# A change to a kernel

A Trainium2 kernel in raw Bass. Each change is traced through the code before it is run; then its result is given, and at the end why.

## The inputs

From the reference program:

~~~python
kernel_name = 'mk_flamingo_gated_d1_seqx_r2_9a6f6f'
~~~

The reference program's inputs, by name, type and shape:

~~~text
x: float32 [4, 1024, 1024]
ctx_1024: float32 [4, 1024, 512]
g_xattn: float32 [1]
g_ffn: float32 [1]
L0_xattn_in_proj_w: float32 [1024, 512]
L0_xattn_conv_w: float32 [1024, 1, 4]
L0_xattn_conv_b: float32 [1024]
L0_xattn_x_proj_w: float32 [64, 1024]
L0_xattn_dt_proj_w: float32 [1024, 32]
L0_xattn_dt_proj_b: float32 [1024]
L0_xattn_A_log: float32 [1024, 16]
L0_xattn_D: float32 [1024]
L0_ffn_router_w: float32 [1024, 16]
L0_ffn_router_b: float32 [16]
L0_ffn_expert_w: float32 [1024, 1024]
L0_ffn_expert_b: float32 [1024]
~~~

## The kernel

This version passes the check below. Parts that the changes do not touch are left out, as marked.

~~~python
from contextlib import ExitStack
import numpy as np
import concourse.bass as bass
from concourse import mybir
ALU = mybir.AluOpType
ACT = mybir.ActivationFunctionType
AX = mybir.AxisListType
F32 = mybir.dt.float32
U32 = mybir.dt.uint32
BF16 = mybir.dt.bfloat16
P = 128
B, L, D = 4, 1024, 1024
DM = 512
KC = DM // P
E = D // P
NS = 16
R = 32
TAPS = 4
HB = 2
T = L // HB
TT = T // P
NC = B * HB
NX = 16
TOPK = B * L // NX
# ... lines 25 to 27 left out
G = E * GQ
QN = 2
QG = NS // QN
NQ = 4
QW = NS // NQ
NG = E * QG
NU = E * NS
NST = 8
NDB = 3
BITS = 30
HALO = TAPS - 1
# ... lines 39 to 50 left out
NP = NG // 2
CM_SLOT = [2 * i + 2 for i in range(NP)]
# ... lines 53 to 69 left out
STEP_SLOT = [s + k for s in UNIT_SLOT for k in (0, 1, 1, 2, 3, 3, 4, 5)]
UO_SLOT = [s + 7 for s in UNIT_SLOT]
NROWS = (B - 1) * E // 2
# ... lines 73 to 82 stand in the diff
    tasks = [(j, k) for j, k in at([s + late_by for s in IN_SLOT], g, h) if k > 1]
    if h == 0:
        tasks += [(j, 1) for j, s in enumerate(IN_FIRST) if s + late_by == g - G]
    return tasks
def n(h, K, k):
    return min(h * K + k, NC * K)
def wait(eng, sem, value):
    if value > 0:
        eng.wait_ge(sem, value)
def n_made(groups, h, g):
    return n(h, len(groups), sum(k <= g for k in groups))
def bank_of(h, k):
    return (h * NU + k) % NDB
def mamba_moe(nc, x, ctxT, g_xattn, g_ffn, winT, conv_w, conv_b, xpT, dtpT, dt_b, a_log, dvec,
              router_w, router_b, expert_w, expert_b, consts, row_masks, out):
    with ExitStack() as ctx:
# ... lines 99 to 102 left out
        def sem(name):
            return ctx.enter_context(nc.semaphore(name))
        bc_dram = nc.dram_tensor("bc_scratch", [NC + 1, 2 * NS, T], F32, kind="Internal").ap()
        x2_dram = nc.dram_tensor("x2_scratch", [NC, P, TT, D], F32, kind="Internal").ap()
        prod_dram = nc.dram_tensor("product_scratch", [NC, P, TT, D], F32, kind="Internal").ap()
# ... lines 108 to 116 left out
        rw = sb("rw", [P, E, NX])
        rb = sb("rb", [1, NX])
# ... lines 119 to 127 left out
        ctx_sb = sb("ctx_sb", [P, KC, T])
        xt = sb("xt", [P, TT, D // 2])
        sz = sb("sz", [P, E // 2, T])
# ... lines 131 to 135 left out
        dtub = sb("dtub", [P, 2, T])
        dtu = [dtub[:, i] for i in range(2)]
        szT = [sb(f"szT{i}", [P, T]) for i in range(2)]
        xpr = sb("xpr", [2 * R, T])
        pairs = [sb(f"states{i}", [P, 2 * QN, T]) for i in range(2)]
# ... lines 141 to 144 left out
        stg = sb("stg", [P, T])
# ... lines 146 to 157 left out
        lg = sb("lg", [P, TT, NX])
# ... lines 159 to 165 left out
        small = sb("small", [P, 16])
        bits = sb("bits", [P, 4], U32)
        bbc = sb("bbc", [P, NS, T])
        cbc = sb("cbc", [P, NS, T])
        pairs += [sb(f"states{i}", [P, 2 * QN, T]) for i in range(2, NST // 2)]
        states = [t[:, QN * i:QN * (i + 1), :] for t in pairs for i in range(2)]
        pDec = [bank(f"pDec{i}") for i in range(NDB)]
        pU = bank("pU")
        pY = bank("pY")
        pA = bank("pA")
        pD = bank("pD")
        pM = bank("pM")
# ... lines 178 to 189 left out
        s_bq = [sem(f"b{q}_in") for q in range(NQ)]
        s_cq = [sem(f"c{q}_in") for q in range(NQ)]
        s_x2w = sem("x2_written")
# ... lines 193 to 201 left out
        s_lga = sem("logits_on_chip")
# ... lines 203 to 208 left out
        s_xfT = sem("xfT_ready")
# ... lines 210 to 217 left out
        s_scan = sem("scan_done")
        s_carry = sem("carry_saved")
        s_y = sem("y_ready")
# ... lines 221 to 233 left out
        s_sm = sem("softmax_steps")
        s_sto = sem("scores_ready")
# ... lines 236 to 241 stand in the diff
        s_off = sem("count_compared")
# ... lines 243 to 248 stand in the diff
        s_wres = sem("expert_weights_in")
        s_moe = sem("product_steps")
        s_pe = sem("product_on_chip")
# ... lines 252 to 257 stand in the diff
        block = ctx.enter_context(nc.Block())
        NW = 11
        EXP = "exp_and_others"
        def spread(t2):
            return t2[:].rearrange("p (a t) -> p a t", a=1).broadcast_to([P, QN, T])
# ... lines 263 to 265 left out
        stage = [*tiles_of(xt), *places[0], *places[1], *tiles_of(pairs[3])]
        stage += [x for i in range(NROWS) for x in places[i % 2]]
        x_rows = x.rearrange("(b h) t d -> b (h t) d", h=HB)
        def eT(e):
            return slice(e * P, (e + 1) * P)
        ebias = steps[:].rearrange("p a t -> p (a t)")
        masks = pairs[1][:, 3, :][:, 0:2 * P + NC]
        same_expert = masks[:, 0:P]
        earlier = masks[:, P:2 * P]
        seg_of = masks[:, 2 * P:2 * P + NC]
        x_last = [xt, ctx_sb]
        wres = bbc[:].rearrange("p s t -> p (s t)").rearrange("p (k d) -> p k d", k=E)
        product_end = {LATE: [None, None, xr[0][:], xr[1][:]],
                       LAST: tiles_of(wk)[:2] + [winb[:].rearrange("p i k t -> p (i k t)"), dtub[:].rearrange("p i t -> p (i t)")]}
        p_turn = [pD, pA, pDec[0], pDec[1]]
        p_end = [pM, pDec[2], pDec[0], pDec[1]]
        units_end = [(LATE, i) for i in range(SLOTTED, 2 * TT)] + [(LAST, i) for i in range(2 * TT)]
        back = [x for t in (cbc, pairs[2], pairs[3], u[0], sz) for x in tiles_of(t)]
        pr, x2b = back[0::2], back[1::2]
        srt, junk, gtm, eqm, cum, sele, ones = (pairs[i // 4][:, i % 4, :] for i in range(7))
        @block.sync
        def _(sp):
            def w(dst, src):
                sp.dma_start(dst, src).then_inc(s_w, 16)
# ... lines 290 to 295 left out
            def store_x2(h, part):
                if h < NC - 1:
                    wait(sp, s_x2, n(h, E, (part + 1) * (E // 2)))
                    sp.dma_start(x2_dram[h, :, :, part * 512:(part + 1) * 512], xt[:]).then_inc(s_x2w, 16)
# ... lines 300 to 302 left out
            def load_gate(h, part):
                wait(sp, s_szp, n(h, E, 2 * (part - 1)) if h or part else 0)
                src = x_rows[h // HB].rearrange("(e p) d -> p e d", p=P)[
                    :, 2 * part:2 * (part + 1), h % HB * T:(h % HB + 1) * T]
                place = part % 2 * 2
                sp.dma_start(sz[:, place:place + 2, :], src).then_inc(s_zx[part % 2], 16)
# ... lines 309 to 317 left out
            def load_x(h, part):
# ... lines 319 to 322 left out
                else:
                    wait(sp, s_x2w, n(h, 32, 16 * part))
                sp.dma_start(x_last[part if h == NC - 1 else 0][:], x[h].rearrange("(t p) d -> p t d", p=P)[
                    :, :, part * 512:(part + 1) * 512]).then_inc(s_x, 16)
            def load_xr(h, t):
                if h == NC - 1:
                    return
                if t == 0:
                    wait(sp, s_x2w, n(h, 32, 32))
# ... lines 332 to 335 left out
                sp.dma_start(xr[t % 2][:], x2_dram[h, :, t, :]).then_inc(s_xr[t % 2], 16)
            def load_step(h, i):
                if h < LATE or (h == LATE and i < SLOTTED * E):
# ... lines 339 to 341 left out
                    wait(sp, s_moe, c - NRING + 1)
                    sp.dma_start(wk[:, c % NRING, :], expert_w[k * P:(k + 1) * P, hh * 512:(hh + 1) * 512]) \
                        .then_inc(s_wk[c % NRING], 16)
            def store_unit(h, i):
                if h < NC - 1:
                    wait(sp, s_pe, n(h, 2 * TT, i + 1))
                    sp.dma_start(prod_dram[h, :, i // 2, i % 2 * 512:(i % 2 + 1) * 512], stg[:]).then_inc(s_pw, 16)
# ... lines 349 to 356 left out
            def load_b(h, q):
                wait(sp, s_scan, n(h - 1, NU, NS * (E - 1) + QW * q + QN + 1))
                broadcast(bbc[:, QW * q:QW * (q + 1), :], h, QW * q).then_inc(s_bq[q], 16)
            def load_c(h, q):
                wait(sp, s_hc, n(h, NP, q + 1 - NQ))
                broadcast(cbc[:, QW * q:QW * (q + 1), :], h, NS + QW * q).then_inc(s_cq[q], 16)
# ... lines 363 to 375 left out
            def side(h, g):
                if h == 0 and g == 0:
                    load_rows(0)
                    load_rows(1)
                for i, k in at(ROW_SLOT, g, h):
                    if k == 0 and i % 4 == 3 and i // 4 + 2 < NROWS:
                        load_rows(i // 4 + 2)
                for i, k in at(WIN_SLOT, g, h):
                    if k > 1:
                        load_win(k, i)
                if h == 0 and g in WIN_FIRST:
                    load_win(1, WIN_FIRST.index(g))
                for i, k in at(DTW_SLOT, g, h):
                    load_dtp(k, i)
                if h == 0 and g == 2:
                    load_gate(0, 0)
                for i, k in at(GATE_SLOT, g, h):
                    load_gate(k, i)
                for i, k in at(STX_SLOT, g, h):
                    store_x2(k, i)
                for i, k in at(LX_SLOT, g, h):
                    load_x(k, i)
                for i, k in at(XR_SLOT, g, h):
                    load_xr(k, i)
                for i, k in at(CTX_SLOT, g, h):
                    load_ctx(k)
                for i, k in at(WK_SLOT, g, h):
                    load_step(k, i)
                for i, k in at(UW_SLOT, g, h):
                    store_unit(k, i)
                for i, k in at(STB_SLOT, g, h):
                    store_bc(k)
                for i, k in at(LB_SLOT, g, h):
                    load_b(k, i)
                for i, k in at(LC_SLOT, g, h):
                    load_c(k, i)
            def half(h, slots=G):
                for g in range(slots):
                    side(h, g)
# ... lines 415 to 418 left out
            for dst, src in ((cw, conv_w), (cb, conv_b), (dtb, dt_b), (dv, dvec), (xp, xpT), (al, a_log),
                             (rw, router_w)):
                w(dst if dst is al else dst[:], src)
# ... lines 422 to 437 left out
            load_b(0, 2)
            load_c(0, 1)
# ... lines 440 to 457 stand in the diff
            sp.dma_start(masks, row_masks).then_inc(s_mask, 16)
# ... lines 459 to 469 stand in the diff
        @block.tensor
        def _(pe):
            def inproj(h, j, gates):
# ... lines 473 to 479 left out
                for part in range(KC):
                    mm = pe.matmul(pA[:], win[j % 2][:, part, :], ctx_sb[:, part, :],
                                   start=(part == 0), stop=(part == KC - 1))
                mm.then_inc(s_in, 1)
            def xproj(h, part, gates):
# ... lines 485 to 487 left out
                for e in range(part * 2, part * 2 + 2):
                    mm = pe.matmul(pA[0:2 * R, :], xp[:, e, :], u[h % 2][:, e, :], start=(e == 0), stop=(e == E - 1))
                if part == 3:
                    mm.then_inc(s_xp, 1)
            def dtproj(h, e):
                wait(pe, s_low, n(h, 1, 1))
                wait(pe, s_dtp[e % 2], n(h, 16 * E // 2, 16 * (e // 2 + 1)))
                wait(pe, s_sp, n(h, E, e))
# ... lines 496 to 502 stand in the diff
                    for t in range(TT):
                        mm = pe.matmul(pY[:, eT(t)], u[h % 2][:, e, eT(t)], ddiag[:], start=(t == 0), stop=False)
                    mm.then_inc(s_skip, 1)
                for i in range(QN):
                    for t in range(TT):
                        mm = pe.matmul(pY[:, eT(t)], states[g % NST][:, i, eT(t)], ident, start=False,
                                       stop=(q == QG - 1 and i == QN - 1 and t == TT - 1), is_transpose=True)
                mm.then_inc(s_ns, 1)
            def turn_gate(h, e, taps, lows):
# ... lines 512 to 515 left out
                for t in range(TT):
                    mm = pe.transpose(pA[:, eT(t)], sz[:, e % (E // 2), eT(t)], ident)
                mm.then_inc(s_szp, 1)
            def turn_xf(h, f, steps_read, logits_before):
# ... lines 520 to 522 left out
                wait(pe, s_lga, logits_before)
                wait(pe, s_xfT, n(h, 2 * TT, f))
                for k in range(4):
                    mm = pe.transpose(pD[:, eT(k)], xr[t % 2][:, eT(4 * (f % 2) + k)], ident)
                mm.then_inc(s_xfp, 1)
            def turn_end(h, f):
                t = f // 2
                pe.wait_ge(s_xf, n(h, TT, t + 1))
                if h == LATE:
                    pe.wait_ge(s_sp, n(NC, E, 0))
                    pe.wait_ge(s_szs, n(NC, E, 0))
                    pe.wait_ge(s_xfT, n(h, 2 * TT, 6))
                    pe.wait_ge(s_lga, n(h, TT, 2))
                elif f < 2:
                    pe.wait_ge(s_scan, n(NC, NU, 0))
                elif f < 4:
                    pe.wait_ge(s_xfT, n(LAST, 2 * TT, 0))
                elif f % 2:
                    pe.wait_ge(s_xfTv, f // 2 - 1)
                else:
                    pe.wait_ge(s_xfT, n(LAST, 2 * TT, f // 2 - 1))
                bank = p_turn[(f - 6 if h == LATE else f + 2) % 4]
                for k in range(4):
                    mm = pe.transpose(bank[:, eT(k)], xr[t % 2][:, eT(4 * (f % 2) + k)], ident)
# ... lines 547 to 559 stand in the diff
                    for k in range(4):
# ... lines 561 to 568 stand in the diff
                wait(pe, s_xfT, n(h, 2 * TT, 2 * t + 2))
                wait(pe, s_sp, steps_read)
                pe.matmul(pD[:, 0:NX], one[:], rb[:], start=True, stop=False)
                for f in range(2):
                    piece = piece_of(h, 2 * t + f)
                    for k in range(4):
                        mm = pe.matmul(pD[:, 0:NX], piece[:, k, :], rw[:, 4 * f + k, :],
                                       start=False, stop=(f == 1 and k == 3))
                mm.then_inc(s_lgm, 1)
            def product_step(h, i):
                unit, k = divmod(i, E)
                t, hh = divmod(unit, 2)
                c = n(h, 2 * TT * E, i)
                if k == 0:
                    wait(pe, s_pe, n(h, 2 * TT, unit))
                if k % 4 == 0:
                    wait(pe, s_xfT, n(h, 2 * TT, 2 * t + k // 4 + 1))
                wait(pe, s_wk[c % NRING], 16 * (c // NRING + 1))
                pe.matmul(pM[:], piece_of(h, 2 * t + k // 4)[:, k % 4, :], wk[:, c % NRING, :],
                          start=(k == 0), stop=(k == E - 1)).then_inc(s_moe, 1)
            def product_end_step(j):
                unit, k = divmod(j, E)
                h, i = units_end[unit]
# ... lines 592 to 597 stand in the diff
                          wres[:, k, hh * 512:(hh + 1) * 512], start=(k == 0), stop=(k == E - 1)).then_inc(s_moe, 1)
            def latest(slots, g):
                when, i, k = max(((s % G) if (s % G) <= g else (s % G) - G, i, s // G + (0 if (s % G) <= g else 1))
                                 for i, s in enumerate(slots))
                return i, k
            def side(h, g):
                e, ke = latest(SZT_SLOT, g)
                gates = n(h - ke, E, e + 1)
                for j, k in at_in(0, h, g):
                    inproj(k, j, gates)
                for i, k in at(XP_SLOT, g, h):
                    xproj(k, i, gates)
                for e, k in at(DTP_SLOT, g, h):
                    f, kf = latest(XFP_SLOT, g)
                    wait(pe, s_xfT, n(h - kf, 2 * TT, f + 1))
                    dtproj(k, e)
                late(h, g)
# ... lines 615 to 619 left out
            def late(h, g):
# ... lines 621 to 631 left out
                for i, k in at(STEP_SLOT, g, h):
                    if k < LATE or (k == LATE and i < SLOTTED * E):
                        product_step(k, i)
            def half(h, slots=G):
                for g in range(slots):
                    side(h, g)
            for j in range(E):
                pe.wait_ge(s_wf[j], 16)
                for part in range(KC):
                    if j == 0:
                        pe.wait_ge(s_cf[part] if part < KC - 1 else s_ctx, 16)
                    mm = pe.matmul(pIn[j][:], win_first[j][:, part, :], ctx_sb[:, part, :],
                                   start=(part == 0), stop=(part == KC - 1))
                mm.then_inc(s_in, 1)
            pe.wait_ge(s_w, 16 * NW)
            pe.wait_ge(s_c, 6)
            for e in range(E):
                pe.wait_ge(s_uf, e + 1)
                mm = pe.matmul(pIn[0][0:2 * R, :], xp[:, e, :], u[0][:, e, :], start=(e == 0), stop=(e == E - 1))
            mm.then_inc(s_xp, 1)
            dtproj(0, 0)
            dtproj(0, 1)
# ... lines 654 to 668 stand in the diff
            pe.wait_ge(s_mask, 16)
            pe.wait_ge(s_x2, n(NC, E, 0))
# ... lines 671 to 688 stand in the diff
            def xin_ready(h, j, bank=pA):
                wait(act, s_in, n(h, E, j + 1))
                wait(act, s_skip, n(h - 2, E, j + 1))
                if h % HB == 0:
                    nc.scalar.copy(halo[:, j, :], bank[:, T - HALO:T])
# ... lines 694 to 706 left out
            def softplus(h, e):
                wait(act, s_dtm, n(h, E, e + 1))
                wait(act, s_dt, n(h, E, e - 1))
                wait(act, s_dec, n(h, NU, NS * (e - 1)))
                nc.scalar.activation(dt[e % 2], pD[:], ACT.Softplus, bias=dtb[:, e:e + 1]).then_inc(s_sp, 1)
            def dtu_copy(h, e):
                wait(act, s_dt, n(h, E, e + 1))
                wait(act, s_bmd, n_made(DVE_GROUPS, h, QG * e - 1))
                nc.scalar.copy(pU[:], dtu[e % 2][:]).then_inc(s_dcp, 1)
            def decays(h, g):
# ... lines 717 to 719 left out
                for i in range(GN):
                    k = g * GN + i
                    wait(act, s_scan, n(h, NU, k - NDB + 1))
                    nc.scalar.activation(pDec[bank_of(h, k)][:], dt[e % 2], ACT.Exp, scale=an[:, k:k + 1]).then_inc(s_dec, 1)
# ... lines 724 to 726 left out
            def gate_out(h, e):
                wait(act, s_szp, n(h, E, e + 1))
                wait(act, s_y, n(h, E, e - 1))
                if h == 0 and e == 1:
                    act.wait_ge(s_ln1b, 1)
                nc.scalar.copy(szT[(e + 1) % 2][:], pA[:]).then_inc(s_szs, 1)
            def row_mean(h, t):
                k = n(h, 3 * TT, 3 * t)
                wait(act, s_xr[t % 2], n(h, 16 * TT // 2, 16 * (t // 2 + 1)))
                nc.scalar.activation(unread[:], xr[t % 2][:], ACT.Copy, accum_out=sums[:, 0, t:t + 1]).then_inc(s_bn, 1)
                act.wait_ge(s_bn, k + 1)
                nc.scalar.activation(nm2[:, t:t + 1], sums[:, 0, t:t + 1], ACT.Copy, scale=-1.0 / D).then_inc(s_bn, 1)
            def row_variance(h, t):
                act.wait_ge(s_bn, n(h, 3 * TT, 3 * t) + 2)
                nc.scalar.activation(unread[:], xr[t % 2][:], ACT.Square, bias=nm2[:, t:t + 1],
                                     accum_out=sums[:, 1, t:t + 1]).then_inc(s_sq, 1)
# ... lines 743 to 745 left out
            def norm_x2(h, t):
                wait(act, s_rs2, n(h, TT, t + 1))
                bias, scale = nb2[:, t:t + 1], rs2[:, t:t + 1]
                if h == LAST:
                    act.wait_ge(s_xfp, n(h, 2 * TT, 2 * (t - 1)))
                    for part in range(2):
                        z = nc.scalar.activation(xr[t % 2][:, part * 512:(part + 1) * 512], x_last[part][:, t, :], ACT.Identity,
                                                 bias=bias, scale=scale)
                else:
                    z = nc.scalar.activation(xr[t % 2][:], xr[t % 2][:], ACT.Identity, bias=bias, scale=scale)
# ... lines 756 to 761 stand in the diff
                wait(act, s_moe, (2 * t0 + 1) * E + 4 * (f0 + 1))
                nc.scalar.copy(xfT[:, p % NPIECE].rearrange("p k t -> p (k t)"), pD[:]).then_inc(s_xfT, 1)
            def xfT_late(f):
                act.wait_ge(s_xfp, n(LATE, 2 * TT, f + 1))
                act.wait_ge(s_bmp, n(NC, len(POOL_GROUPS), 0))
                nc.scalar.copy(dtub[:, f - 6], p_turn[f - 6][:]).then_inc(s_xfT, 1)
            def xfT_last(f):
                act.wait_ge(s_xfp, n(LAST, 2 * TT, f + 1))
                if f == 0:
                    act.wait_ge(s_skip, n(NC, E, 0))
                nc.scalar.copy(u[1][:, f, :], p_turn[(f + 2) % 4][:]).then_inc(s_xfT, 1)
            def unit_out(h, i):
                done = n(h, 2 * TT, i)
                wait(act, s_moe, E * (done + 1))
                wait(act, s_pw, 16 * done)
                nc.scalar.copy(stg[:], pM[:]).then_inc(s_pe, 1)
            def unit_end(j):
                h, i = units_end[j]
# ... lines 780 to 794 stand in the diff
                for e in range(2 * part, 2 * part + 2):
                    gate = sz[:, e % (E // 2), :]
                    nc.scalar.activation(gate, gate, ACT.Silu, bias=ln1[:, h // HB, 1, e:e + 1],
                                         scale=ln1[:, h // HB, 0, e:e + 1]).then_inc(s_sz, 1)
            def logits_out(h, t):
# ... lines 800 to 802 left out
                nc.scalar.copy(lg[:, t, :], pD[:, 0:NX]).then_inc(s_lga, 1)
            def router_exp(h):
                wait(act, s_sm, n(h, 3, 1))
                for t in range(TT):
                    z = nc.scalar.activation(lg[:, t, :], lg[:, t, :], ACT.Exp, bias=mx[:, t:t + 1])
                z.then_inc(s_ex, 1)
            def scores(h):
                wait(act, s_sm, n(h, 3, 3))
                for t in range(TT):
                    z = nc.scalar.activation(S_tok[:, t, h, :], lg[:, t, :], ACT.Copy, scale=rc[:, t:t + 1])
                z.then_inc(s_sto, 1)
            def row_task(i):
                pair, task = divmod(i, 4)
# ... lines 816 to 818 left out
                b, e = divmod(E + k, E)
# ... lines 820 to 823 left out
                if task < 2:
                    nc.scalar.activation(unread[:], tile, ACT.Copy, accum_out=sums1[:, t:t + 1]).then_inc(s_rows, 1)
# ... lines 826 to 828 left out
                if task >= 2:
                    nc.scalar.activation(unread[:], tile, ACT.Square, bias=nm1[:, b, e:e + 1],
                                         accum_out=sq1[:, b, e:e + 1]).then_inc(s_rows, 1)
            def late(h, g):
# ... lines 833 to 841 left out
                for t, k in at(XF_SLOT, g, h):
                    norm_x2(k, t)
# ... lines 844 to 849 left out
                for _, k in at(EXP_SLOT, g, h):
                    router_exp(k)
                for _, k in at(ST_SLOT, g, h):
                    scores(k)
                for i, k in at(UO_SLOT, g, h):
                    unit_out(k, i)
            def half(h, slots=G):
                for g in range(slots):
                    if h < NC:
                        decays(h, g)
                    for e, k in at(DIAG_SLOT, g, h):
                        diagonal(k, e)
                    for j, k in at_in(XIN_AT, h, g):
                        xin_ready(k, j)
                    for _, k in at(LOW_SLOT, g, h):
                        low(k)
                    for e, k in at(DCP_SLOT, g, h):
                        dtu_copy(k, e)
                    late(h, g)
                    steps_due = at(SP_SLOT, g, h)
                    silus = at(SILU_SLOT, g, h)
                    gates = at(SZ_SLOT, g, h)
                    for e, k in steps_due:
                        softplus(k, e)
                    for part, k in silus:
                        silu_u(k, part)
                    for part, k in gates:
                        gate_silu(k, part)
                    if steps_due or silus or gates:
                        nc.scalar.preload_act_table_set(EXP)
# ... lines 880 to 893 left out
            nc.scalar.preload_act_table_set(EXP)
            dtu_copy(0, 0)
# ... lines 896 to 904 stand in the diff
            norm_x2(LAST, 2)
            router_exp(LATE)
            xfT_last(2)
            scores(LATE)
            norm_x2(LAST, 3)
            xfT_last(4)
            xfT_last(6)
# ... lines 912 to 933 stand in the diff
                if i == 0:
                    wait(dve, s_xin, n(h, E, j + 1))
                else:
                    dve.wait_ge(s_cv, n(h, HALO * E, HALO * j + i))
                dst = u[h % 2][:, j, HALO - i:T]
                nc.vector.scalar_tensor_tensor(out=dst, in0=bank[:, 0:T - HALO + i], scalar=cw[:, j, i:i + 1], in1=dst,
                                               op0=ALU.mult, op1=ALU.add).then_inc(s_cv, 1)
            def times_b(h, g):
                e, q = divmod(g, QG)
# ... lines 943 to 945 left out
                wait(dve, s_ns, n(h, NG, g - NST + 1))
                nc.vector.tensor_tensor(states[g % NST], spread(pU), bbc[:, QN * q:QN * (q + 1), :], ALU.mult) \
                    .then_inc(s_bmd, 1)
            def scan_of(h, k):
                g, i = divmod(k, QN)
                e, q = divmod(g, QG)
# ... lines 952 to 956 left out
                if h % HB and k % QW == 0:
                    dve.wait_ge(s_carry, h // HB * NP + k // QW + 1)
                wait(dve, s_dec, n(h, NU, k + 1))
                st = states[g % NST][:, i, :]
                nc.vector.tensor_tensor_scan(st, pDec[bank_of(h, k)][:], st,
                                             0.0 if h % HB == 0 else carry[:, e, k % NS:k % NS + 1],
                                             ALU.mult, ALU.add).then_inc(s_scan, 1)
            def y_out(h, e):
                wait(dve, s_ns, n(h, NG, QG * (e + 1)))
                wait(dve, s_szs, n(h, E, e + 1))
                nc.vector.tensor_tensor(pY[:], pY[:], szT[(e + 1) % 2][:], ALU.mult).then_inc(s_y, 1)
            def add_x(h, e):
                wait(dve, s_y, n(h, E, e + 1))
                part, i = divmod(e, E // 2)
                if i == 0:
                    wait(dve, s_x, n(h, 32, 16 * (part + 1)))
                xe = x_last[part if h == NC - 1 else 0][:, :, eT(i)]
                nc.vector.tensor_tensor(xe, pY[:].rearrange("p (t d) -> p t d", t=TT), xe, ALU.add).then_inc(s_x2, 1)
# ... lines 975 to 987 left out
            def ln1_variance(k):
                if k:
                    dve.wait_ge(s_rows, 5 * NROWS)
                    nc.vector.tensor_scalar(ve1[:, 1:B, :], sq1[:, 1:B, :], 1.0 / D, EPS, ALU.mult, ALU.add).then_inc(s_ln1v, 1)
                else:
                    dve.wait_ge(s_ln1, E)
                    nc.vector.tensor_scalar(ve1[:, 0, :], mv1[:, :, 1], EPS, None, ALU.add).then_inc(s_ln1v, 1)
# ... lines 995 to 1003 left out
            def ln2_stats(h, t):
# ... lines 1005 to 1016 left out
                nc.vector.tensor_scalar(ve2[:, t:t + 1], mv2[:, t, 1:2], EPS, None, ALU.add).then_inc(s_bn, 1)
            def softmax_in(h):
                dve.wait_ge(s_lga, n(h, TT, TT))
                nc.vector.tensor_reduce(mx[:], lg[:], AX.X, ALU.max, negate=True).then_inc(s_sm, 1)
            def softmax_out(h):
                wait(dve, s_ex, n(h, 1, 1))
                nc.vector.tensor_reduce(sm[:], lg[:], AX.X, ALU.add).then_inc(s_sm, 1)
# ... lines 1024 to 1036 left out
            def half(h, slots=G):
                for g in range(slots):
                    for i, k in at(BM_SLOT, g, h):
                        if i in DVE_GROUPS:
                            times_b(k, i)
                    for i in range(GN):
                        if h < NC:
                            scan_of(h, GN * g + i)
                        if i == 0:
                            add_xs(h, g)
                    for i in range(HALO):
                        for j, k in at_in(CONV_AT + min(i, 1), h, g):
                            conv(k, j, i)
                    late(h, g)
                    if G * h + g == 1:
                        ln1_bias(0)
                    if G * h + g == LN1_SLOT:
                        ln1_variance(1)
                    if G * h + g == LN1_SLOT + 2:
                        ln1_bias(1)
# ... lines 1057 to 1065 left out
            nc.vector.tensor_scalar(an[:], al, -1.0, None, ALU.mult).then_inc(s_c, 1)
            nc.vector.tensor_scalar(dvt[:], dv[:], tg[:, 0:1], None, ALU.mult)
            nc.vector.tensor_reduce(csc[:, 0:1], con[:, R + NS:2 * R], AX.X, ALU.add)
            nc.vector.tensor_reduce(csc[:, 1:2], con[:, 0:R + NS], AX.X, ALU.add).then_inc(s_c, 1)
            dve.wait_ge(s_c, 5)
            nc.vector.scalar_tensor_tensor(out=csc[:, 2:3], in0=csc[:, 0:1], scalar=tg[:, 0:1], in1=csc[:, 1:2],
                                           op0=ALU.mult, op1=ALU.add).then_inc(s_c, 1)
# ... lines 1073 to 1078 left out
                conv_first(j)
            ln1_stats(2)
            ln1_stats(3)
# ... lines 1082 to 1087 stand in the diff
                nc.vector.tensor_copy(u[1][:, f, :], p_turn[(f + 2) % 4][:]).then_inc(s_xfTv, 1)
            for t in range(TT):
                ln2_stats(LAST, t)
            xfT_last(1)
            softmax_in(LATE)
            xfT_last(3)
            softmax_out(LATE)
            xfT_last(5)
            xfT_last(7)
            softmax_in(LAST)
            softmax_out(LAST)
# ... lines 1099 to 1101 left out
            nc.vector.memset(cand, 1 << (BITS - 1))
            nc.vector.memset(other, 3 << (BITS - 2)).then_inc(s_b, 1)
            dve.wait_ge(s_srt, 1)
            nc.vector.tensor_copy(srt, pY[:]).then_inc(s_b, 1)
            for i in range(BITS):
                bit = 1 << (BITS - 1 - i)
# ... lines 1108 to 1110 left out
                nc.vector.tensor_scalar(junk, srt, cand.bitcast(F32), 0.0, ALU.is_ge, ALU.add,
                                        accum_out=small[:, 0:1]).then_inc(s_b, 2)
                dve.wait_ge(s_cnt, i + 1)
                nc.vector.tensor_scalar(off, pD[:, 0:1], float(TOPK), float(bit), ALU.is_lt, ALU.mult).then_inc(s_off, 1)
                dve.wait_ge(s_off, i + 1)
                nc.vector.tensor_tensor(thr if i == BITS - 1 else cand, cand if i == BITS - 1 else other, off,
# ... lines 1117 to 1141 stand in the diff
                return pr[i % NSLOT] if i < NBACK else product_end[h][t]
            def biased(i):
                h, t = divmod(i, TT)
                if i < NBACK:
                    dve.wait_ge(s_ld[i % NSLOT], 32 * (i // NSLOT + 1))
                else:
                    dve.wait_ge(s_pe, n(h, 2 * TT, 2 * t + 2))
                product = product_at(i)
                nc.vector.tensor_tensor(product, product, ebias, ALU.add).then_inc(s_o1, 1)
# ... lines 1151 to 1157 stand in the diff
                    for part in range(2):
                        half_of = product[:, part * 512:(part + 1) * 512]
                        z = nc.vector.scalar_tensor_tensor(out=half_of, in0=half_of, scalar=scale, in1=x_last[part][:, t, :],
                                                           op0=ALU.mult, op1=ALU.add)
                else:
                    if i >= NBACK:
                        dve.wait_ge(s_ld[slot], 32 * (i // NSLOT) + 16)
# ... lines 1165 to 1173 stand in the diff
        def _(pool):
            def step_times_u(h, e):
                wait(pool, s_sp, n(h, E, e + 1))
                wait(pool, s_dcp, n(h, E, e - 1))
                nc.gpsimd.tensor_tensor(dtu[e % 2][:], dt[e % 2], u[h % 2][:, e, :], ALU.mult).then_inc(s_dt, 1)
            def times_b(h, g):
                e, q = divmod(g, QG)
# ... lines 1181 to 1183 left out
                wait(pool, s_ns, n(h, NG, g - NST + 1))
                nc.gpsimd.tensor_tensor(states[g % NST], spread(dtu[e % 2]), bbc[:, QN * q:QN * (q + 1), :], ALU.mult) \
                    .then_inc(s_bmp, 1)
            def times_c(h, i):
                e, q = divmod(i, NQ)
                if e == 0:
                    wait(pool, s_cq[q], n(h, 16, 16))
                wait(pool, s_scan, n(h, NU, QW * (i + 1)))
                st = pairs[i % (NST // 2)][:]
                if h % HB == 0:
                    nc.gpsimd.tensor_copy(carry[:, e, q * QW:(q + 1) * QW], st[:, :, T - 1]).then_inc(s_carry, 1)
                    pool.wait_ge(s_carry, h // HB * NP + i + 1)
                nc.gpsimd.tensor_tensor(st, st, cbc[:, QW * q:QW * (q + 1), :], ALU.mult).then_inc(s_hc, 1)
            def add_halo(h, part):
# ... lines 1198 to 1200 left out
                for i in range(HALO):
                    tap = cw[:, blocks, i:i + 1].broadcast_to([P, E // 2, HALO - i])
                    nc.gpsimd.tensor_tensor(halw[i][:, blocks, :], halo[:, blocks, i:HALO], tap, ALU.mult).then_inc(s_hw, 1)
                for i in range(HALO):
# ... lines 1205 to 1207 left out
                    dst = u[h % 2][:, blocks, 0:HALO - i]
                    nc.gpsimd.tensor_tensor(dst, dst, halw[i][:, blocks, :], ALU.add).then_inc(s_hal, 1)
            def rstd2(h, t):
                wait(pool, s_bn, n(h, 3 * TT, 3 * t + 3))
                nc.gpsimd.tensor_tensor(rs2[:, t:t + 1], ve2[:, t:t + 1], mhalf[:], ALU.pow).then_inc(s_pr, 1)
                pool.wait_ge(s_pr, n(h, TT, t + 1))
# ... lines 1214 to 1220 stand in the diff
                for g in range(slots):
                    for i, k in at(BM_SLOT, g, h):
                        if i in POOL_GROUPS:
                            times_b(k, i)
                    late(h, g)
                    for e, k in at(DTU_SLOT, g, h):
                        step_times_u(k, e)
                    if G * h + g == LN1_SLOT + 1:
                        ln1_rstd(slice(1, B), 2)
                    for part, k in at(HALO_SLOT, g, h):
                        if k % HB:
                            add_halo(k, part)
# ... lines 1233 to 1242 left out
            for h in range(NC):
                half(h)
            half(NC, REST)
# ... lines 1246 to 1251 stand in the diff
    early = same & (seg[:, None] < seg[None, :])
    of = seg[:, None] == np.arange(NC)[None, :]
# ... lines 1254 to 1256 left out
def kernel(**inputs):
# ... lines 1258 to 1260 left out
    ctx = a["ctx_1024"].reshape(NC, T, KC, P).transpose(0, 3, 2, 1)
    arrays = {
        "x": a["x"].reshape(NC, T, D),
# ... lines 1264 to 1269 left out
        "xpT": by_block(a["L0_xattn_x_proj_w"].T),
# ... lines 1271 to 1285 left out
    o = nc.dram_tensor("out", (NC, T, D), F32, kind="ExternalOutput").ap()
# ... lines 1287 to 1289 left out
~~~

## The check

Each version is built for the chip and then run in the instruction-level simulator with its race detector on. The run must end, and the outputs must be finite and agree with the reference within bounds. A version can fail by a data race, a semaphore race, a deadlock, NaN or inf, wrong values, a read of memory that it has not written, or a refusal by the build. The simulator fills memory that was never written with NaN and refuses most reads of bytes that still belong to an earlier tile. The race detector takes semaphore waits and drains, with what follows from them, as order. Queue order serves between TensorE's matmuls and transposes, except in the row-tile case below; on another engine it does not order a compute instruction's write after an earlier compute instruction's read, whatever the distance. It also counts as data races, when nothing orders them, two engines on one PSUM bank and 32-partition quadrant, reads included; two matmuls from different row tiles of one tiling mode into one bank and quadrant; and two Pool instructions in which different Q7 cores both read or both write the same 16 partitions, the cores being counted from each operand's start partition. A wait on an engine's compute instruction covers its earlier compute instructions. Most reads of SBUF or PSUM bytes last written under another tensor's name are refused, padding included.

## Change 1, to the kernel above

~~~diff
--- before.py
+++ after.py
@@ -73,10 +73,13 @@
 ROW_SLOT = [8 + 5 * (i // 4) + i % 4 for i in range(4 * NROWS)]
 LN1_SLOT = ROW_SLOT[-1] + 2
 REST = 8
-SLOTTED = 4
+EARLY = [0, 2, 5, 8]
+SLOTTED = 3
+WK_REST = 4
 NRING, NPIECE = 5, 3
 NSLOT = 9
 NBACK = (NC - 1) * TT - 2
+LAG = 2
 def at(slots, g, h):
     return [(i, h - s // G) for i, s in enumerate(slots) if s % G == g and 0 <= h - s // G < NC]
 def at_in(late_by, h, g):
@@ -236,6 +239,7 @@
         s_dt = sem("dt_ready")
         s_dcp = sem("dtu_in_psum")
         s_hc = sem("states_times_c")
+        s_hcv = sem("last_states_times_c")
         s_x2 = sem("x2_ready")
         s_srt = sem("scores_turned")
         s_b = sem("search_step")
@@ -243,6 +247,7 @@
         s_cnt = sem("counts_summed")
         s_sel = sem("selection_step")
         s_sp2 = sem("selection_sums")
+        s_above = sem("above_threshold")
         s_mask = sem("masks_in")
         s_big = sem("expert_bias_in")
         s_wk = [sem(f"expert_ring{i}_in") for i in range(NRING)]
@@ -252,6 +257,7 @@
         s_pw = sem("product_written")
         s_ld = [sem(f"tile{i}_back") for i in range(NSLOT)]
         s_o1 = sem("product_biased")
+        s_o1p = sem("product_biased_pool")
         s_o = sem("tile_done")
         s_st = [sem(f"out{i}_written") for i in range(NSLOT + 1)]
         LAST, LATE = NC - 1, NC - 2
@@ -440,18 +446,24 @@
             load_dtp(0, 2)
             for h in range(NC):
                 half(h)
+            half(NC, WK_REST)
             sp.wait_ge(s_bmd, n(NC, len(DVE_GROUPS), 0))
             sp.wait_ge(s_bmp, n(NC, len(POOL_GROUPS), 0))
             for k in range(E):
                 sp.dma_start(wres[:, k, :], expert_w[k * P:(k + 1) * P, :]).then_inc(s_wres, 16)
-            half(NC, REST)
+            for g in range(WK_REST, REST):
+                side(NC, g)
             store_unit(LATE, SLOTTED - 1)
             def load_back(i):
                 h, t = divmod(i, TT)
-                sp.wait_ge(s_pw, 16 * 2 * (i + 1))
-                sp.dma_start(pr[i], prod_dram[h, :, t, :]).then_inc(s_ld[i], 16)
-                sp.dma_start(x2b[i], x2_dram[h, :, t, :]).then_inc(s_ld[i], 16)
-            sp.wait_ge(s_hc, n(NC, NP, 0))
+                slot = i % NSLOT
+                wait(sp, s_st[slot], 16 * (i // NSLOT))
+                if i < NBACK:
+                    sp.wait_ge(s_pw, 16 * 2 * (i + 1))
+                    sp.dma_start(pr[slot], prod_dram[h, :, t, :]).then_inc(s_ld[slot], 16)
+                sp.dma_start(x2b[slot], x2_dram[h, :, t, :]).then_inc(s_ld[slot], 16)
+            sp.wait_ge(s_hc, NC * NP - 1)
+            sp.wait_ge(s_hcv, QN)
             sp.wait_ge(s_ns, n(NC, NG, 0))
             sp.wait_ge(s_szp, n(NC, E, 0))
             sp.wait_ge(s_x2w, n(NC - 1, 32, 0))
@@ -459,11 +471,14 @@
             sp.dma_start(ebias, expert_b.rearrange("(a f) -> a f", a=1).broadcast_to([P, D])).then_inc(s_big, 16)
             for i in range(NSLOT):
                 load_back(i)
+            store_unit(LATE, SLOTTED)
             for i in range(NC * TT):
                 h, t = divmod(i, TT)
                 sp.wait_ge(s_o, i + 1)
                 slot = i % NSLOT if i < NBACK else NSLOT
                 sp.dma_start(out[h, t * P:(t + 1) * P, :], pr[slot] if i < NBACK else product_end[h][t]).then_inc(s_st[slot], 16)
+                if i >= LAG and i - LAG + NSLOT < LAST * TT:
+                    load_back(i - LAG + NSLOT)
             for i in range(NSLOT):
                 sp.wait_ge(s_st[i], 16 * len(range(i, NBACK, NSLOT)))
             sp.wait_ge(s_st[NSLOT], 16 * (NC * TT - NBACK))
@@ -496,7 +511,10 @@
                 pe.matmul(pD[:], dtp[e % 2][:], xpr[0:R, :], start=True, stop=True).then_inc(s_dtm, 1)
             def sum_states(h, g):
                 e, q = divmod(g, QG)
-                wait(pe, s_hc, n(h, NP, g // 2 + 1))
+                if h == LAST and g // 2 == NP - 1:
+                    pe.wait_ge(s_hcv, QN)
+                else:
+                    wait(pe, s_hc, n(h, NP, g // 2 + 1))
                 if q == 0:
                     wait(pe, s_x2, n(h, E, e))
                     wait(pe, s_diag, n(h, E, e + 1))
@@ -547,13 +565,13 @@
                 mm.then_inc(s_xfp, 1)
             def logits_end(h, t):
                 if h == LATE:
-                    pe.wait_ge(s_pe, n(h, 2 * TT, SLOTTED))
+                    pe.wait_ge(s_scan, n(NC, NU, 0))
                     pe.wait_ge(s_xfT, n(h, 2 * TT, 2 * t + 2))
                 else:
                     pe.wait_ge(s_bmd, n(NC, len(DVE_GROUPS), 0))
                     pe.wait_ge(s_xfT, n(LAST, 2 * TT, t + 1))
                     pe.wait_ge(s_xfTv, t + 1)
-                dst = (pM if h == LATE else pU)[:, t * NX:(t + 1) * NX]
+                dst = (pDec[2] if h == LATE else pU)[:, t * NX:(t + 1) * NX]
                 pe.matmul(dst, one[:], rb[:], start=True, stop=False)
                 for f in range(2):
                     piece = piece_of(h, 2 * t + f)
@@ -561,8 +579,8 @@
                         mm = pe.matmul(dst, piece[:, k, :], rw[:, 4 * f + k, :], start=False, stop=(f == 1 and k == 3))
                 mm.then_inc(s_lgm, 1)
             def piece_of(h, f):
-                if h == LAST or (h == LATE and f >= 6):
-                    piece = u[1][:, f, :] if h == LAST else dtub[:, f - 6]
+                if h == LAST or (h == LATE and f >= 5):
+                    piece = u[1][:, f, :] if h == LAST else dtub[:, f - 6] if f > 5 else szT[1][:]
                     return piece.rearrange("p (k t) -> p k t", k=4)
                 return xfT[:, (h * 2 * TT + f) % NPIECE]
             def logits(h, t, steps_read):
@@ -592,6 +610,8 @@
                 t, hh = divmod(i, 2)
                 if j == 0:
                     pe.wait_ge(s_wres, 16 * E)
+                if unit == 1 and k == 0:
+                    pe.wait_ge(s_lga, n(LATE, TT, TT))
                 if k == 0:
                     pe.wait_ge(s_pe, n(LATE, 2 * TT, SLOTTED + max(unit - len(p_end) + 1, 0)))
                 pe.matmul(p_end[unit % len(p_end)][:], piece_of(h, 2 * t + k // 4)[:, k % 4, :],
@@ -654,15 +674,17 @@
             for h in range(NC):
                 half(h)
             half(NC, REST)
-            logits_end(LATE, 2)
             turn_end(LATE, 6)
             turn_end(LATE, 7)
+            logits_end(LATE, 2)
             turn_end(LAST, 0)
             turn_end(LAST, 1)
             logits_end(LATE, 3)
             for t in range(1, TT):
                 turn_end(LAST, 2 * t)
                 turn_end(LAST, 2 * t + 1)
+                for j in range(EARLY[t - 1], EARLY[t]):
+                    product_end_step(j)
                 logits_end(LAST, t - 1)
             logits_end(LAST, TT - 1)
             pe.wait_ge(s_sto, n(NC, 1, 0))
@@ -671,18 +693,22 @@
             for j in range(TT):
                 mm = pe.transpose(pY[:, eT(j)], S_tok[:, j, :, :].rearrange("p c s -> p (c s)"), ident)
             mm.then_inc(s_srt, 1)
+            first = EARLY[-1]
             for i in range(BITS):
                 pe.wait_ge(s_b, 2 + 3 * i + 2)
                 pe.matmul(pD[:, 0:1], same_expert, small[:, 0:1], start=True, stop=True).then_inc(s_cnt, 1)
-                product_end_step(i)
+                product_end_step(first + i)
             pe.wait_ge(s_sel, 3)
-            pe.matmul(pD[:, 2:3], same_expert, small[:, 1:2], start=True, stop=True)
-            pe.matmul(pD[:, 4:5], earlier, cum[:, T - 1:T], start=True, stop=True).then_inc(s_sp2, 1)
-            pe.wait_ge(s_sel, 8)
+            pe.matmul(pD[:, 2:3], same_expert, small[:, 1:2], start=True, stop=False)
+            pe.matmul(pD[:, 2:3], earlier, cum[:, T - 1:T], start=False, stop=True).then_inc(s_sp2, 1)
+            pe.wait_ge(s_above, 2)
             for j in range(TT):
-                mm = pe.matmul(pY[:, j * NC:(j + 1) * NC], sele[:, eT(j)], seg_of, start=True, stop=True)
+                pe.matmul(pY[:, j * NC:(j + 1) * NC], gtm[:, eT(j)], seg_of, start=(j == 0), stop=False)
+            pe.wait_ge(s_sel, 6)
+            for j in range(TT):
+                mm = pe.matmul(pY[:, j * NC:(j + 1) * NC], sele[:, eT(j)], seg_of, start=False, stop=(j == TT - 1))
             mm.then_inc(s_sp2, 1)
-            for j in range(BITS, len(units_end) * E):
+            for j in range(first + BITS, len(units_end) * E):
                 product_end_step(j)
         @block.scalar
         def _(act):
@@ -756,6 +782,10 @@
                 z.then_inc(s_xf, 1)
             def xfT_out(h, f):
                 wait(act, s_xfp, n(h, 2 * TT, f + 1))
+                if h == LATE and f == 5:
+                    act.wait_ge(s_y, n(LAST, E, E - 1))
+                    nc.scalar.copy(szT[1][:], pD[:]).then_inc(s_xfT, 1)
+                    return
                 p = n(h, 2 * TT, f)
                 t0, f0 = divmod(p - NPIECE, 2)
                 wait(act, s_lgm, t0 + 1)
@@ -780,15 +810,17 @@
                 act.wait_ge(s_moe, E * (n(h, 2 * TT, i) + 1))
                 if j == 0:
                     act.wait_ge(s_xfp, n(NC, 2 * TT, 0))
-                nc.scalar.copy(product_end[h][i // 2][:, i % 2 * 512:(i % 2 + 1) * 512], p_end[j % len(p_end)][:]) \
-                    .then_inc(s_pe, 1)
+                if j == 0:
+                    act.wait_ge(s_pw, 16 * n(LATE, 2 * TT, i))
+                place = product_end[h][i // 2][:, i % 2 * 512:(i % 2 + 1) * 512] if j else stg[:]
+                nc.scalar.copy(place, p_end[j % len(p_end)][:]).then_inc(s_pe, 1)
             def logits_end(h):
                 act.wait_ge(s_lgm, n(h, TT, TT))
                 if h == LAST:
                     act.wait_ge(s_sto, n(h, 1, 0))
                     nc.scalar.copy(lg[:].rearrange("p t s -> p (t s)"), pU[:, 0:TT * NX]).then_inc(s_lga, TT)
                 else:
-                    nc.scalar.copy(lg[:, 2:4, :].rearrange("p t s -> p (t s)"), pM[:, 2 * NX:TT * NX]).then_inc(s_lga, 2)
+                    nc.scalar.copy(lg[:, 2:4, :].rearrange("p t s -> p (t s)"), pDec[2][:, 2 * NX:TT * NX]).then_inc(s_lga, 2)
             def gate_silu(h, part):
                 wait(act, s_zx[part % 2], n(h, 32, 16 * (part // 2 + 1)))
                 act.wait_ge(s_ln1b, 2 if h >= HB else 1)
@@ -896,9 +928,9 @@
             for h in range(NC):
                 half(h)
             half(NC, REST)
+            norm_x2(LAST, 0)
             xfT_late(6)
             xfT_late(7)
-            norm_x2(LAST, 0)
             norm_x2(LAST, 1)
             xfT_last(0)
             logits_end(LATE)
@@ -912,22 +944,8 @@
             logits_end(LAST)
             router_exp(LAST)
             scores(LAST)
-            def load_again(i):
-                h, t = divmod(i, TT)
-                slot = i % NSLOT
-                act.wait_ge(s_st[slot], 16 * (i // NSLOT))
-                if i < NBACK:
-                    nc.scalar.dma_start(pr[slot], prod_dram[h, :, t, :]).then_inc(s_ld[slot], 16)
-                nc.scalar.dma_start(x2b[slot], x2_dram[h, :, t, :]).then_inc(s_ld[slot], 16)
-            act.wait_ge(s_pw, 16 * n(LATE, 2 * TT, SLOTTED))
-            act.wait_ge(s_x2w, n(LAST, 32, 0))
-            again = iter(range(NSLOT, (NC - 1) * TT))
             for j in range(len(units_end)):
                 unit_end(j)
-                for _ in range(2 if j > 5 else 0):
-                    load_again(next(again))
-            for i in again:
-                load_again(i)
         @block.vector
         def _(dve):
             def conv(h, j, i, bank=pA):
@@ -1082,6 +1100,12 @@
             ln1_variance(0)
             for h in range(NC):
                 half(h)
+            dve.wait_ge(s_cq[NQ - 1], n(LAST, 16, 16))
+            dve.wait_ge(s_scan, n(NC, NU, 0))
+            for i in range(QN):
+                st = pairs[(NP - 1) % (NST // 2)][:, QN * i:QN * (i + 1), :]
+                nc.vector.tensor_tensor(st, st, cbc[:, QW * (NQ - 1) + QN * i:QW * (NQ - 1) + QN * (i + 1), :],
+                                        ALU.mult).then_inc(s_hcv, 1)
             half(NC, REST)
             def xfT_last(f):
                 dve.wait_ge(s_xfp, n(LAST, 2 * TT, f + 1))
@@ -1117,25 +1141,21 @@
                                         ALU.bitwise_xor).then_inc(s_b, 1)
             dve.wait_ge(s_b, 2 + 3 * BITS)
             thf = thr.bitcast(F32)
-            nc.vector.tensor_scalar(gtm, srt, thf, 0.0, ALU.is_gt, ALU.add, accum_out=small[:, 1:2])
+            nc.vector.tensor_scalar(gtm, srt, thf, 0.0, ALU.is_gt, ALU.add, accum_out=small[:, 1:2]).then_inc(s_above, 1)
             nc.vector.tensor_scalar(eqm, srt, thf, None, ALU.is_equal).then_inc(s_sel, 1)
             dve.wait_ge(s_sel, 1)
             nc.vector.tensor_tensor_scan(cum, ones, eqm, 0.0, ALU.mult, ALU.add).then_inc(s_sel, 2)
+            nc.vector.tensor_tensor(eqm, eqm, srt, ALU.mult).then_inc(s_sel, 1)
             dve.wait_ge(s_sp2, 1)
-            nc.vector.tensor_scalar(small[:, 3:4], pD[:, 2:3], -1.0, float(TOPK), ALU.mult, ALU.add).then_inc(s_sel, 1)
-            dve.wait_ge(s_sel, 4)
-            nc.vector.tensor_tensor(small[:, 4:5], small[:, 3:4], pD[:, 4:5], ALU.subtract).then_inc(s_sel, 1)
+            nc.vector.tensor_scalar(small[:, 4:5], pD[:, 2:3], -1.0, float(TOPK), ALU.mult, ALU.add).then_inc(s_sel, 1)
             dve.wait_ge(s_sel, 5)
             nc.vector.scalar_tensor_tensor(out=sele, in0=cum, scalar=small[:, 4:5], in1=eqm,
                                            op0=ALU.is_le, op1=ALU.mult).then_inc(s_sel, 1)
-            dve.wait_ge(s_sel, 6)
-            nc.vector.tensor_tensor(sele, sele, gtm, ALU.add).then_inc(s_sel, 1)
-            dve.wait_ge(s_sel, 7)
-            nc.vector.tensor_tensor(sele, sele, srt, ALU.mult).then_inc(s_sel, 1)
+            dve.wait_ge(s_moe, E * n(LATE, 2 * TT, 6))
             dve.wait_ge(s_sp2, 2)
             nc.vector.tensor_scalar(coef, pY[:, 0:TT * NC].rearrange("p (t c) -> p t c", t=TT), tg[:, 1:2], None,
                                     ALU.mult).then_inc(s_sel, 1)
-            dve.wait_ge(s_sel, 9)
+            dve.wait_ge(s_sel, 7)
             dve.wait_ge(s_big, 16)
             def product_at(i):
                 h, t = divmod(i, TT)
@@ -1151,7 +1171,10 @@
             def finish(i):
                 h, t = divmod(i, TT)
                 slot = i % NSLOT
-                dve.wait_ge(s_o1, i + 1)
+                if i < NSLOT:
+                    dve.wait_ge(s_o1p, i + 1)
+                else:
+                    dve.wait_ge(s_o1, i + 1 - NSLOT)
                 scale = coef[:, t, h:h + 1]
                 product = product_at(i)
                 if h == LAST:
@@ -1165,9 +1188,8 @@
                     z = nc.vector.scalar_tensor_tensor(out=product, in0=product, scalar=scale, in1=x2b[slot],
                                                        op0=ALU.mult, op1=ALU.add)
                 z.then_inc(s_o, 1)
-            biased(0)
             for i in range(NC * TT):
-                if i + 1 < NC * TT:
+                if NSLOT <= i + 1 < NC * TT:
                     biased(i + 1)
                 finish(i)
         @block.gpsimd
@@ -1214,7 +1236,8 @@
                 nc.gpsimd.tensor_tensor(nb2[:, t:t + 1], nm2[:, t:t + 1], rs2[:, t:t + 1], ALU.mult).then_inc(s_rs2, 1)
             def late(h, g):
                 for i, k in at(CM_SLOT, g, h):
-                    times_c(k, i)
+                    if k * NP + i < NC * NP - 1:
+                        times_c(k, i)
                 for t, k in at(RS_SLOT, g, h):
                     rstd2(k, t)
             def half(h, slots=G):
@@ -1246,6 +1269,12 @@
             for t in range(TT):
                 pool.wait_ge(s_xf, n(LATE, TT, t + 1))
                 rstd2(LAST, t)
+            pool.wait_ge(s_big, 16)
+            for i in range(NSLOT):
+                pool.wait_ge(s_ld[i], 32)
+                nc.gpsimd.tensor_tensor(pr[i], pr[i], ebias, ALU.add).then_inc(s_o1p, 1)
+            pool.wait_ge(s_above, 1)
+            nc.gpsimd.tensor_tensor(gtm, gtm, srt, ALU.mult).then_inc(s_above, 1)
 def _row_masks():
     seg, ex = np.arange(P) // NX, np.arange(P) % NX
     same = ex[:, None] == ex[None, :]
~~~

### Trace

1. The hunks, in order.
- Constants: `SLOTTED` 4→3, with `EARLY`, `WK_REST`, `LAG` new; `REST = 8` stays.
- Semaphores: `s_hcv`, `s_above`, `s_o1p` are new.
- SP: `wres` (in `bbc`) loads after four slots of the tail; `load_back` takes a slot ring; `store_unit(LATE, SLOTTED)` is added; later reloads move here from ACT.
- PE: the last `sum_states` waits on `s_hcv`; the LATE logits go to `pDec[2]`; piece 5 of LATE lives in `szT[1]`; unit 0 of `units_end` runs early; `pD[:, 2:3]` accumulates two matmuls; `pY` accumulates `gtm` then `sele`.
- ACT: `xfT_out` has a branch for f == 5; `unit_end(0)` writes `stg`; `norm_x2(LAST, 0)` moves up; the DMA reloads go.
- DVE: the last state product, a shorter selection, `biased` only from tile 9.
- Pool: skips the last `times_c`, adds the bias to nine tiles and multiplies `gtm` by `srt`.

2. Constants. E = 8, T = 512, TT = 4, NC = 8, LAST = 7, LATE = 6, QN = 2, QG = 8, QW = 4, NG = 64, NP = 32. `units_end` now starts at (LATE, 3) and has 5 + 8 = 13 units.

3. Last state product. Pool's new guard drops only k = 7, i = 31, so `s_hc` ends at 255, which is what SP waits for. DVE takes `pairs[31 % 4]`, both halves, `cbc[:, 12:14]` and `cbc[:, 14:16]`, after `s_cq[3]` and `s_scan`, and raises `s_hcv` to 2. PE's g = 62 and 63 wait for 2. h = 7 is odd, so no carry copy is lost. Both operands are SBUF and legal on DVE. This closes.

4. Does piece 5 of LATE in `szT[1]` clobber a gate? `gate_out` writes `szT[(e + 1) % 2]`, so `szT[1]` serves e = 0, 2, 4, 6. `s_y >= n(7, 8, 7) = 63` means that `y_out` of e = 6 has read it, and e = 7 uses `szT[0]`. The bytes are safe. Whether ACT reaches that wait after its own `gate_out(LAST, 6)` depends on slot tables that are left out.

5. Ring of xfT pieces. Unit (LATE, 3) reads pieces 50 and 51, in ring places 2 and 0. Piece 52 takes place 1, after `s_moe >= 49 * 8 + 8 = 400`, which the slotted steps reach. Piece 53 would have taken place 2; it goes to `szT[1]` instead. The reuse is sound.

6. Who performs unit (LATE, 3) now? `product_step` runs for `k < LATE or (k == LATE and i < SLOTTED * E)`, so LATE supplies i = 0..23. Slotted steps total 48 * 8 + 24 = 408, so `s_moe` is 408 when PE leaves `half(NC, REST)`. The remaining eight steps of unit 3 come from `product_end_step(0..7)`, at j 0–1, 2–4 and 5–7, each inside the loop after `turn_end(LAST, 2 * t)` and its partner.

7. Who evacuates it? New `unit_end(0)` does, waiting for `s_moe >= 8 * 52 = 416`. But the slotted call remains: `for i, k in at(UO_SLOT, g, h): unit_out(k, i)`, with no test on `SLOTTED`. The question is whether `at(UO_SLOT, ...)` yields (3, LATE) by slot 7 of the tail. `UNIT_SLOT` is not printed, but the passing code decides it. There PE's `logits_end` for LATE waited `s_pe >= n(6, 8, 4) = 52`, and ACT called `logits_end(LATE)`, which needs those matmuls, before any `unit_end`. ACT's tail after `half(NC, REST)` is printed in full and calls no `unit_out`. So 52 increments had to come from the slotted `unit_out` calls: 48 for blocks 0..5 and four for LATE. A LAST unit among them would have waited for `s_moe` above 448, which only the tail reaches, so it could not stand in.

8. Does anything move that slot? `UO_SLOT = [s + 7 for s in UNIT_SLOT]` stands above `SLOTTED`, and `G`, `REST` and `at` are unchanged. So `unit_out(LATE, 3)` still runs inside ACT's `half`, no later than its last tail slot. Its values are done = n(6, 8, 3) = 51, and `wait(act, s_moe, E * (done + 1))` asks for 416.

9. Can PE reach 416 while ACT stands there? After its slots PE meets `turn_end(LATE, 6)`, `turn_end(LATE, 7)` and `logits_end(LATE, 2)`, then `turn_end(LAST, 0)`, which waits `s_xf >= n(7, 4, 1) = 29`. That count is raised by `norm_x2(LAST, 0)`, which ACT issues after `half(NC, REST)`. The Trainium skill's PSUM page says ScalarE's queue is strict FIFO, so nothing behind the blocked `unit_out` runs. PE holds at 408 at best, before j = 0, and even the eighth early step needs `norm_x2(LAST, 3)`. ACT waits for 416. The cycle closes whichever instruction arrives first.

10. Is there another source of `s_moe`? The two printed matmul lines in `product_step` and `product_end_step` are the only increments printed, and the latter runs nowhere before the tail. Nothing breaks the cycle.

11. A companion mismatch is on SP: `store_unit(LATE, SLOTTED - 1)` is now unit 2. The passing code's ACT waited for `s_pw` of 52 stores with only unit 3 stored explicitly, so unit 2's store was slotted. It would be stored a second time, and `s_pw` would run one store ahead. This agrees with step 7: the slot tables still describe four slotted units.

12. Remaining places, briefly. `pDec[2]` for the LATE logits follows `s_scan` of every block, so the scans have read it; unit 1 in the same bank waits for `s_lga` of LATE. `stg` in `unit_end(0)` waits for `s_pw`, which step 11 makes one store early. The accumulating `pD[:, 2:3]` pair is one group, start then stop. In `pY` only j == 0 carries start, the other columns find cleared bits and overwrite, and `sele` adds; by the PSUM page's rule that is sound. Pool's operands are all SBUF. `sele` for equals reads `eqm` times `srt`, covered by `s_sel` 5. `s_o1p` counts tiles 0..8 and `s_o1` counts from tile 9, matching `finish`.

13. Weighing. The only certain fault met is the ACT–PE cycle: ACT wants 416 product steps in a tail slot while PE can supply 408 before it needs ACT's later `norm_x2(LAST, 0)`. The doubled store and any disorder on `stg` or `s_pw` are lesser, and the reloads that trust `s_pw` lie behind that point. The forecast is that the run stops in a deadlock near the end of the pipeline.

Verdict before the run: it deadlocks (chance of passing: 6 in 100).

### Result

The version failed with a data race.

~~~text
RaceCondition: Single-core race (core 0)
WRITE(product_scratch) without proper synchronization with prior op WRITE(product_scratch) that updates product_written to 816, but this WRITE only waited on product_written >= 800. Both are SDMA packets (numbered per (queue, engine) ring, over the whole run, in the order their producers registered them): prior is packets on HWDGE queue of SP (qSPDynamicHW) engines 0,1,2,3,4,5,6,7,8,9,10,11,12,13,14,15 (#802 on engine 0); current is packets on HWDGE queue of SP (qSPDynamicHW) engines 0,1,2,3,4,5,6,7,8,9,10,11,12,13,14,15 (#811 on engine 0): same ring (engine 0), but no packet from #802 up to ( [cut]
Prior Instruction I-1605 :  SP DMACopy wait:S[product_on_chip]>=51 out=[dt.float32@product_scratch_set+3146752:[[4096, 128], [1, 512]]] in=[dt.float32@stg_set:[[512, 128], [1, 512]]] queue=qSPDynamicHW mode=Copy oob_is_err=True cce_op=AluOpType.bypass single_packet=False ant_dge_precooked=True  update:S[product_written]+=16
Current Instruction I-1617 :  SP DMACopy wait:S[product_on_chip]>=51 out=[dt.float32@product_scratch_set+3146752:[[4096, 128], [1, 512]]] in=[dt.float32@stg_set:[[512, 128], [1, 512]]] queue=qSPDynamicHW mode=Copy oob_is_err=True cce_op=AluOpType.bypass single_packet=False ant_dge_precooked=True  update:S[product_written]+=16
~~~

## Trying a fix

Step 11 found it: I-1605 and I-1617 both store LATE unit 2; the second waited only for `s_pw` 800, not 816. The explicit store must go. Steps 7–9 found its twin: slotted `unit_out` needs the `SLOTTED` bound. Separately, `eqm`'s overwrite gets a wait after the scan's read.

~~~diff
--- before.py
+++ after.py
@@ -454,5 +454,4 @@
             for g in range(WK_REST, REST):
                 side(NC, g)
-            store_unit(LATE, SLOTTED - 1)
             def load_back(i):
                 h, t = divmod(i, TT)
@@ -885,5 +884,6 @@
                     scores(k)
                 for i, k in at(UO_SLOT, g, h):
-                    unit_out(k, i)
+                    if k < LATE or (k == LATE and i < SLOTTED):
+                        unit_out(k, i)
             def half(h, slots=G):
                 for g in range(slots):
@@ -1146,4 +1146,5 @@
             dve.wait_ge(s_sel, 1)
             nc.vector.tensor_tensor_scan(cum, ones, eqm, 0.0, ALU.mult, ALU.add).then_inc(s_sel, 2)
+            dve.wait_ge(s_sel, 3)
             nc.vector.tensor_tensor(eqm, eqm, srt, ALU.mult).then_inc(s_sel, 1)
             dve.wait_ge(s_sp2, 1)
~~~

Unit 2 is stored once, so `s_pw` reaches 816 before `unit_end(0)` writes `stg`, and 832 after unit 3's store. ACT passes its slots at 408 steps, and `s_pe` 52 comes from `unit_end(0)` alone. The new wait on `s_sel` 3 is met by the scan itself. The main risk is `szT[1]`: the slot of piece 5 against the last gates is not printed, so a deadlock there remains possible. Chance of passing: 77 in 100.

The patched version passed the check.

The pass confirms that the patched version is free of the race and ends; it was not run on a chip. Deleting the second store cures the fault, and the `unit_out` bound keeps the change's early steps. The third hunk rests on the check's rule that VectorE's queue does not order a write after an earlier read: the scan reads `eqm`, the multiply overwrites it, and the only wait before it was for `s_sel` 1. No message named `eqm`.

## Why change 1 failed

The deciding rule is in the message and in the Trainium skill's DMA page: one queue or engine does not order a DMA's write after an earlier DMA's write; a wait on the first one's completion semaphore does. Before the change, `SLOTTED = 4` made the explicit line unit 3, which the slots left out.

Both stores read `stg`, so they write equal bytes unless ACT refills it in between. What the pair alone does on a chip is unclear.

The trace in hindsight. Step 11 found the pair, but asked only how far `s_pw` runs ahead, and step 13 ranked "The doubled store" as lesser and called the ACT–PE cycle "The only certain fault met". It was assumed that two stores on SP's queue cause no fault by themselves. `store_unit` waits only for `s_pe`, never for the earlier store, so the overlap in one place of `prod_dram` was in the printed lines.

The ranking also left out where SP stands: its wait for 51 is met before ACT blocks at 416, so the race comes up before a hang can be declared.

The cycle of steps 7 to 9 holds in the code, but no run showed it: the race stopped the first run. The patched version does not have it, because `if k < LATE or (k == LATE and i < SLOTTED):` now guards that call.

Step 12 also missed a place: it checked that `sele` reads the finished product in `eqm`, but not that the multiply overwrites `eqm` with no wait for the scan that reads it. By the check's rule VectorE's queue does not order that write after the read; the doubled store alone shows that the cycle was not the only fault in the printed lines.

To carry over. When a constant that divides work between slotted and explicit calls changes, list which calls perform each unit; a DMA store issued twice to one place is a race unless the second is ordered after the first's completion, as a wait on its completion semaphore does, even on one queue.
